# A change to a kernel

A Trainium2 kernel in raw Bass. Each change is traced through the code before it is run; then its result is given, and at the end why.

## The inputs

The reference program's inputs, by name, type and shape:

~~~text
x: float32 [16, 100, 256]
ctx_1024: float32 [16, 361, 256]
mask_Bx1x1xS2_ff1: float32 [16, 1, 1, 361]
L0_xattn_wq: float32 [256, 256]
L0_xattn_bq: float32 [256]
L0_xattn_wk: float32 [256, 256]
L0_xattn_bk: float32 [256]
L0_xattn_wv: float32 [256, 256]
L0_xattn_bv: float32 [256]
L0_xattn_wo: float32 [256, 256]
L0_xattn_bo: float32 [256]
L0_ffn_norm_g: float32 [256]
L0_ffn_norm_b: float32 [256]
L0_ffn_slot_g: float32 [256]
L0_ffn_slot_b: float32 [256]
L0_ffn_scale: float32 [1]
L0_ffn_slot_embeds: float32 [16, 64, 256]
L0_ffn_Wg: float32 [16, 256, 512]
L0_ffn_bg: float32 [16, 512]
L0_ffn_Wu: float32 [16, 256, 512]
L0_ffn_bu: float32 [16, 512]
L0_ffn_Wd: float32 [16, 512, 256]
L0_ffn_bd: float32 [16, 256]
~~~

## The kernel

This version passes the check below. Parts that the changes do not touch are left out, as marked.

~~~python
from contextlib import ExitStack
import concourse.bass as bass
from concourse import mybir
ALU = mybir.AluOpType
ACT = mybir.ActivationFunctionType
AX = mybir.AxisListType
F32 = mybir.dt.float32
F32R = mybir.dt.float32r
BF16 = mybir.dt.bfloat16
F16 = mybir.dt.float16
P = 128
BANK = 512
B, N, S, D = 16, 100, 361, 256
H = 16
HD = D // H
SCALE_INV = HD ** 0.5
MASK_ADD = 1e9
LN_EPS = 1e-5
E, SL, F = 16, 64, 512
PRODUCTS = [(0, 0), (1, 0), (0, 1), (1, 1), (2, 0), (0, 2)]
KQ_LOADS = 2 * len(PRODUCTS) + 1
ROWS_A = HD * len(PRODUCTS) + 3
ROWS_B = ROWS_A + 2
KC, NKC = 121, 3
KLAST = S - KC * (NKC - 1)
HH = H // 2
HB = HH // 2
NHALF = 2 * NKC
NB = 2 * NHALF
NG = H // 2
NBUF = 3
SLOTS = 14
AT = {
    "rows": 0, "max": 0, "maxT": 9, "max_parts": 9,
    "low": 2, "pv": 3,
    "v": (0, 1, 2), "v_hi": (2, 3), "v_res": (2, 3), "v_mid": (3, 4),
    "sum": 0, "att_n": 1, "att": 2, "attT": 4, "attT_out": 5, "y": 6, "x1": 6,
    "k": (5, 8), "k_out": (6, 9), "ln": 3, "xl": 5, "xlT": 7, "xlT_out": 8,
    "q": 9, "q_out": 10, "kq_hi": 11, "kq_res": 11, "kq_mid": 12,
}
OW = 3 * HD + 1
V_GROUPS = [(0, 2), (2, 3)]
def kc_size(j):
    return KC if j < NKC - 1 else KLAST
def at(ap, b):
    v = ap[bass.ds(b, 1)]
    names = " ".join("abcd"[:len(v.shape) - 1])
    return v.rearrange(f"o {names} -> (o {names.split()[0]}) {' '.join(names.split()[1:])}")
def at_mid(t, b):
    return t[:, bass.ds(b, 1), :].rearrange("p o d -> p (o d)")
def v_part(t, r, j0, j1, kn):
    return t[0:kn, j0:j1, :, r * HD:(r + 1) * HD]
def v_heads(t, j0, j1, kn):
    return t[0:kn, j0:j1, :].rearrange("p j (h d) -> p j h d", d=HD)
def v_ps_heads(t, kn):
    return t[0:kn].rearrange("p j (h d) -> p j h d", d=HD)
SC = E * SL // P
SG = SC // 2
BH = B // 2
ROWS = BH * SL
FC = F // P
def bg_col(t, pair, e, c):
    return t[:, 0, bass.ds(2 * pair + e, 1), c]
def bu_col(t, pair, e, c):
    return t[:, 1, bass.ds(2 * pair + e, 1), c]
def attention_phase(nc, ctx, a, keep):
    x, ctxT, mask = a["x"], a["ctxT"], a["mask"]
    x1_all, x_all = keep["x1"], keep["xn"]
    ident = keep["ident"]
    def sb(name, shape, dt):
        return ctx.enter_context(nc.sbuf_tensor(name, shape, dt))
    def sem(name):
        return ctx.enter_context(nc.semaphore(name))
    def banks(name):
        return [ctx.enter_context(nc.psum_tensor(f"{name}{i}", [P, BANK], F32)) for i in range(2)]
    proj, rows_ps, cols_ps, out_ps = banks("at_proj"), banks("at_rows"), banks("at_cols"), banks("at_out")
    k_ps = [t[:, 0:S] for t in proj]
    xlT_ps = proj[0][:, 0:2 * N].rearrange("p (c n) -> p c n", c=2)
    q_ps = proj[0][:, 2 * N:4 * N].rearrange("p (c n) -> p c n", c=2)
    attT_ps = proj[1][:, 0:2 * N].rearrange("p (c n) -> p c n", c=2)
    maxT_ps = rows_ps[0][0:H, S:S + N]
    y_ps = proj[1][0:N, D:2 * D]
    v_ps = [proj[0][:, :].rearrange("p (j d) -> p j d", j=2), proj[1][:, D:2 * D].rearrange("p (j d) -> p j d", j=1)]
    o_ps = [t[0:N, 0:HH * OW].rearrange("p (h w) -> p h w", h=HH) for t in out_ps]
    w = {n: sb(f"w_{n}", [P, 2, D], F32) for n in ("q", "k", "v", "o")}
    bq, bk = sb("bq", [P, 2], F32), sb("bk", [P, 2], F32)
    bv, bo = sb("bv", [N, D], F32), sb("bo", [N, D], F32)
    mask_in, mask_f, mask_r = sb("mask_in", [B, S], F32), sb("mask_f", [B, S], F32), sb("mask_r", [B, S], F32)
    mask_p = sb("mask_p", [B, 3, S], BF16)
    cx = [sb(f"cx{i}", [P, 2, S], F32) for i in range(NBUF)]
    stats, mv, rstd = sb("stats", [N, 6], F32), sb("mv", [N, 2], F32), sb("rstd", [N, 1], F32)
    var_eps, neg_half = sb("var_eps", [N, 1], F32), keep["neg_half"]
    xl, xlT = sb("xl", [N, D], F32), sb("xlT", [P, 2, N], F32)
    kq_f, kq_r = sb("kq_f", [P, 2, S + N], F32), sb("kq_r", [P, 2, S + N], F32)
    kq_p = sb("kq_p", [P, 2, 3, S + N], BF16)
    kq = [sb(f"kq{i}", [ROWS_B, H, S + N], BF16) for i in range(NBUF)]
    v_r = sb("v_r", [KC, NKC, D], F32)
    v3 = [sb(f"v3_{i}", [KC, NKC, H, OW], BF16) for i in range(NBUF)]
    head_max = sb("head_max", [N, H], F32)
    max_p = sb("max_p", [H, 2, N], BF16)
    p_f = [sb(f"p_f{i}", [KC, HH, N], F32) for i in range(NHALF)]
    p_h = [sb(f"p_h{i}", [KC, HH, N], F16) for i in range(NHALF)]
    p_l = [sb(f"p_l{i}", [KC, HH, N], F16) for i in range(NHALF)]
    o_sum, r_den = sb("o_sum", [N, H, HD], F32), sb("r_den", [N, H], F32)
    att_n, att = sb("att_n", [N, H, HD], F32), sb("att", [N, D], F32)
    attT = sb("attT", [P, 2, N], F32)
    kq_dram = [nc.dram_tensor(f"kq_parts{i}", [D, 3, S + N], BF16, kind="Internal").ap() for i in range(NBUF)]
    mask_dram = nc.dram_tensor("mask_parts", [B, 3, S], BF16, kind="Internal").ap()
    max_dram = [nc.dram_tensor(f"max_parts{i}", [2, H, N], BF16, kind="Internal").ap() for i in range(NBUF)]
    w_in = {n: sem(f"w{n}_in") for n in w}
    vec_in, mask_ld = sem("vec_in"), sem("mask_ld")
    mask_step, mask_done, mask_stored = sem("mask_step"), sem("mask_done"), sem("mask_stored")
    rows_set, ones_set = sem("rows_set"), sem("ones_set")
    ctx_in, x_in, base_ready = [sem(f"ctx_in{i}") for i in range(3)], [sem(f"x_in{i}") for i in range(2)], sem("base_ready")
    ln_stats, ln_mv, ln_var, ln_rstd, xl_ready = sem("ln_stats"), sem("ln_mv"), sem("ln_var"), sem("ln_rstd"), sem("xl_ready")
    xlT_done, xlT_ready, q_done, k_done, v_done = sem("xlT_done"), sem("xlT_ready"), sem("q_done"), sem("k_done"), sem("v_done")
    k_f_ready, q_f_ready = sem("k_f_ready"), sem("q_f_ready")
    kq_hi, kq_res, kq_mid, kq_lo = sem("kq_hi"), sem("kq_res"), sem("kq_mid"), sem("kq_lo")
    parts_stored, kq_in = sem("parts_stored"), [sem(f"kq_in{i}") for i in range(NBUF)]
    v_hi, v_res, v_mid, v_lo = sem("v_hi"), sem("v_res"), sem("v_mid"), sem("v_lo")
    s_done, max_ready, maxT_done, max_hi, max_lo = sem("s_done"), sem("max_ready"), sem("maxT_done"), sem("max_hi"), sem("max_lo")
    max_stored, maxrow_in = sem("max_stored"), sem("maxrow_in")
    st_done, p_f_ready, p_hi, p_lo_dve, p_lo_pool, pv_done = (
        sem("st_done"), sem("p_f_ready"), sem("p_hi"), sem("p_lo_dve"), sem("p_lo_pool"), sem("pv_done"))
    osum_ready, rden_ready, attn_ready, att_ready = sem("osum_ready"), sem("rden_ready"), sem("attn_ready"), sem("att_ready")
    attT_done, attT_ready, y_done, x1_ready = sem("attT_done"), sem("attT_ready"), sem("y_done"), sem("x1_ready")
    def steps(eng, step):
        for t in range(-3, 2):
            step(t, t, 0)
        trips = (B - 6) // NBUF
        with eng.Fori(0, trips) as trip:
            for i in range(NBUF):
                step(NBUF * trip + 2 + i, 2 + i, trip)
        for t in range(NBUF * trips + 2, B + 1):
            step(t, t, 0)
    def stages(t):
        return 0 <= t - 1 < B, 0 <= t < B, 0 <= t + 1 < B, 0 <= t + 2 < B, t + 3 < B
    pool_halves = (1, 4)
    dve_halves = [i for i in range(NHALF) if i not in pool_halves]
    def wait_p_lo(eng, b, i):
        if i in pool_halves:
            eng.wait_ge(p_lo_pool, b * len(pool_halves) + pool_halves.index(i) + 1)
        else:
            eng.wait_ge(p_lo_dve, b * len(dve_halves) + dve_halves.index(i) + 1)
    def low_part(eng, e, b, t, i, done):
        kn = kc_size(i // 2)
        e.wait_ge(p_f_ready, NB * b + 2 * i + 2)
        e.wait_ge(p_hi, NB * b + 2 * i + 2)
        if t >= 1:
            e.wait_ge(pv_done, NHALF * (b - 1) + i + 1)
        eng.tensor_tensor(p_l[i][0:kn], p_f[i][0:kn], p_h[i][0:kn], ALU.subtract).then_inc(done, 1)
    waited = keep["waited"]
    block = ctx.enter_context(nc.Block())
    @block.sync
    def _(sp):
        def load_w(n):
            sp.dma_start(w[n][:], a["w" + n].rearrange("(c p) n -> p c n", p=P)).then_inc(w_in[n], 16)
        def load_ctx(n, par, done=ctx_in[2]):
            sp.dma_start(cx[par][:], at(ctxT, n).rearrange("(c p) k -> p c k", p=P)).then_inc(done, 16)
# ... lines 160 to 177 left out
        def step(b, t, trip):
            out, weights, maxima, values, keys = stages(t)
            if maxima:
                m, i = b + 1, (t + 1) % NBUF
                sp.wait_ge(max_hi, m + 1)
# ... lines 183 to 190 left out
            if keys:
                p, i = b + 3, (t + 3) % NBUF
                if weights:
                    sp.wait_ge(st_done, NB * (b + 1))
                sp.dma_start(kq[i][3 * 32:ROWS_A, :, 0:S],
                             at(mask_dram, p).rearrange("r (o k) -> r o k", o=1).broadcast_to([3, H, S])
                             ).then_inc(kq_in[i], 16)
                sp.wait_ge(kq_hi, p + 1)
                sp.wait_ge(kq_mid, p + 1)
                sp.wait_ge(kq_lo, p + 1)
                sp.dma_start(kq_dram[i].rearrange("(c p) r k -> p c r k", p=P), kq_p[:]).then_inc(parts_stored, 16)
                sp.wait_ge(parts_stored, 16 * p + 16)
                by_head = kq_dram[i].rearrange("(h d) r k -> d h r k", d=HD)
                for n, (kp, qp) in enumerate(PRODUCTS):
                    rows = slice(HD * n, HD * n + HD)
                    sp.dma_start(kq[i][rows, :, 0:S], by_head[:, :, kp, 0:S]).then_inc(kq_in[i], 16)
                    sp.dma_start(kq[i][rows, :, S:S + N], by_head[:, :, qp, S:S + N]).then_inc(kq_in[i], 16)
        steps(sp, step)
    @block.gpsimd
    def _(pool):
        def residual(lo, hi):
            nc.gpsimd.tensor_tensor(x1_all[:, lo:hi], x_all[:, lo:hi], bo[:].rearrange("p (o d) -> p o d", o=1).broadcast_to([N, hi - lo, D]),
                                    ALU.add).then_inc(base_ready, 1)
        def step(b, t, trip):
            out, weights, maxima, values, keys = stages(t)
            p, n, m = b + 3, b + 2, b + 1
            if keys:
                pool.wait_ge(ln_mv, p + 1)
                if t >= -2:
                    pool.wait_ge(xl_ready, p)
                pool.sem_inc(waited, 1)
                nc.gpsimd.tensor_scalar(var_eps[:], mv[:, 1:2], LN_EPS, None, ALU.add).then_inc(ln_var, 1)
                pool.wait_ge(ln_var, p + 1)
                nc.gpsimd.tensor_tensor(rstd[:], var_eps[:], neg_half[0:N, :], ALU.pow).then_inc(ln_rstd, 1)
            if weights:
                low_part(nc.gpsimd, pool, b, t, pool_halves[0], p_lo_pool)
            if values:
                for g, (j0, j1) in enumerate(V_GROUPS):
                    kn = KC if j1 < NKC else KLAST
                    pool.wait_ge(v_res, 2 * n + g + 1)
                    pool.wait_ge(v_mid, 2 * n + g + 1)
                    nc.gpsimd.tensor_tensor(v_part(v3[(t + 2) % NBUF], 2, j0, j1, kn), v_heads(v_r, j0, j1, kn),
                                            v_part(v3[(t + 2) % NBUF], 1, j0, j1, kn), ALU.subtract).then_inc(v_lo, 1)
            if weights:
                low_part(nc.gpsimd, pool, b, t, pool_halves[1], p_lo_pool)
            if keys:
                pool.wait_ge(kq_res, p + 1)
                pool.wait_ge(kq_mid, p + 1)
                if t >= -2:
                    pool.wait_ge(parts_stored, 16 * p)
                nc.gpsimd.tensor_tensor(kq_p[:, :, 2, :], kq_r[:], kq_p[:, :, 1, :], ALU.subtract).then_inc(kq_lo, 1)
            if t == -3:
                pool.wait_ge(vec_in, 64)
                pool.wait_ge(x_in[0], 16)
                residual(0, 4)
            if t == -2:
                pool.wait_ge(x_in[1], 16)
                residual(4, B)
        steps(pool, step)
    @block.vector
    def _(dve):
        for i in range(NBUF):
            dve.memset(kq[i][3 * 32:ROWS_B, :, :], 1.0).then_inc(rows_set, 1)
            dve.memset(v3[i][:, :, :, 3 * HD:OW], 1.0).then_inc(ones_set, 1)
        dve.wait_ge(mask_ld, 16)
        nc.vector.tensor_scalar(mask_f[:], mask_in[:], -1.0, MASK_ADD * SCALE_INV, ALU.add, ALU.mult).then_inc(mask_step, 1)
        dve.wait_ge(mask_step, 1)
        nc.vector.tensor_copy(mask_p[:, 0, :], mask_f[:]).then_inc(mask_step, 1)
        dve.wait_ge(mask_step, 2)
        nc.vector.tensor_tensor(mask_r[:], mask_f[:], mask_p[:, 0, :], ALU.subtract).then_inc(mask_step, 1)
        dve.wait_ge(mask_step, 3)
        nc.vector.tensor_copy(mask_p[:, 1, :], mask_r[:]).then_inc(mask_step, 1)
        dve.wait_ge(mask_step, 4)
        nc.vector.tensor_tensor(mask_p[:, 2, :], mask_r[:], mask_p[:, 1, :], ALU.subtract).then_inc(mask_done, 1)
        def step(b, t, trip):
            out, weights, maxima, values, keys = stages(t)
            p, n, m = b + 3, b + 2, b + 1
            def head_maxima(h):
                dve.wait_ge(s_done, H * m + h + 1)
                if h == 0 and t >= 0:
                    dve.wait_ge(maxT_done, m)
                nc.vector.tensor_reduce(head_max[:, h:h + 1], rows_ps[h % 2][0:N, 0:S], AX.X, ALU.max).then_inc(max_ready, 1)
            def value_rest(g):
                j0, j1 = V_GROUPS[g]
                kn = KC if j1 < NKC else KLAST
                dve.wait_ge(v_hi, 2 * n + g + 1)
                if t >= -1:
                    dve.wait_ge(v_lo, 2 * n)
                nc.vector.tensor_tensor(v_heads(v_r, j0, j1, kn), v_ps_heads(v_ps[g], kn),
                                        v_part(v3[(t + 2) % NBUF], 0, j0, j1, kn), ALU.subtract).then_inc(v_res, 1)
            for s in range(SLOTS):
                if maxima and s - AT["max"] in range(NG):
                    head_maxima(2 * (s - AT["max"]))
                    head_maxima(2 * (s - AT["max"]) + 1)
                for i in dve_halves:
                    if weights and s == AT["low"] + 2 * i:
                        low_part(nc.vector, dve, b, t, i, p_lo_dve)
                if s == AT["ln"] and keys:
                    dve.wait_ge(x_in[0 if t < 1 else 1], 16)
                    if t >= -2:
                        dve.wait_ge(ln_rstd, p)
                    nc.vector.bn_stats(stats[:], at_mid(x_all, p)).then_inc(ln_stats, 1)
                    dve.wait_ge(ln_stats, p + 1)
                    dve.sem_inc(waited, 1)
                    nc.vector.bn_aggr(mv[:], stats[:]).then_inc(ln_mv, 1)
                if s == AT["xl"] and keys:
                    dve.wait_ge(ln_rstd, p + 1)
                    if t >= -2:
                        dve.wait_ge(xlT_done, p)
                    nc.vector.tensor_scalar(xl[:], at_mid(x_all, p), mv[:, 0:1], rstd[:], ALU.subtract, ALU.mult).then_inc(xl_ready, 1)
                if s == AT["sum"] and out:
                    dve.wait_ge(pv_done, NHALF * b)
                    if t >= 2:
                        dve.wait_ge(attn_ready, b - 1)
                    for g in range(2):
                        hs = slice(HH * g, HH * g + HH)
                        nc.vector.tensor_reduce(o_sum[:, hs, :], o_ps[g][:, :, 0:3 * HD].rearrange("p h (r d) -> p h d r", r=3),
                                                AX.X, ALU.add).then_inc(osum_ready, 1)
                        nc.vector.reciprocal(r_den[:, hs], o_ps[g][:, :, 3 * HD]).then_inc(rden_ready, 1)
                if s == AT["att_n"] and out:
                    dve.wait_ge(osum_ready, 2 * b)
                    dve.wait_ge(rden_ready, 2 * b)
                    if t >= 2:
                        dve.wait_ge(att_ready, b - 1)
                    nc.vector.tensor_tensor(att_n[:], o_sum[:], r_den[:].rearrange("p (h o) -> p h o", o=1).broadcast_to([N, H, HD]),
                                            ALU.mult).then_inc(attn_ready, 1)
                if s == AT["att"] and out:
                    dve.wait_ge(attn_ready, b)
                    dve.wait_ge(vec_in, 64)
                    if t >= 2:
                        dve.wait_ge(attT_done, b - 1)
                    nc.vector.tensor_tensor(att[:], att_n[:].rearrange("p h d -> p (h d)"), bv[:], ALU.add).then_inc(att_ready, 1)
                if s == AT["kq_res"] and keys:
                    dve.wait_ge(kq_hi, p + 1)
                    if t >= -2:
                        dve.wait_ge(kq_lo, p)
                    nc.vector.tensor_tensor(kq_r[:], kq_f[:], kq_p[:, :, 0, :], ALU.subtract).then_inc(kq_res, 1)
                if s == AT["x1"] and out:
                    dve.wait_ge(y_done, b)
                    dve.wait_ge(base_ready, 2)
                    nc.vector.tensor_tensor(at_mid(x1_all, b - 1), y_ps, at_mid(x1_all, b - 1), ALU.add).then_inc(x1_ready, 1)
                if s == AT["max_parts"] and maxima:
                    dve.wait_ge(maxT_done, m + 1)
                    if t >= 0:
                        dve.wait_ge(max_stored, 16 * m)
                    nc.vector.tensor_scalar(max_p[:, 0, :], maxT_ps, -1.0, None, ALU.mult).then_inc(max_hi, 1)
                    dve.wait_ge(max_hi, m + 1)
                    nc.vector.scalar_tensor_tensor(max_p[:, 1, :], maxT_ps, -1.0, max_p[:, 0, :], ALU.mult, ALU.subtract).then_inc(max_lo, 1)
                for g in range(2):
                    if s == AT["v_res"][g] and values:
                        value_rest(g)
        steps(dve, step)
    @block.scalar
    def _(act):
        act.dma_start(mask_in[:], mask).then_inc(mask_ld, 16)
        act.wait_ge(vec_in, 64)
        def step(b, t, trip):
            out, weights, maxima, values, keys = stages(t)
            p, n, m = b + 3, b + 2, b + 1
            def keys_out(c):
                act.wait_ge(k_done, 2 * p + c + 1)
                if t >= -2:
                    act.wait_ge(kq_res, p)
                nc.scalar.activation(kq_f[:, c, 0:S], k_ps[c], ACT.Identity, bias=bk[:, c:c + 1]).then_inc(k_f_ready, 1)
            def value_hi(g):
                j0, j1 = V_GROUPS[g]
                kn = KC if j1 < NKC else KLAST
                act.wait_ge(v_done, 2 * n + g + 1)
                if t >= 1:
                    act.wait_ge(pv_done, NHALF * b)
                nc.scalar.activation(v_part(v3[(t + 2) % NBUF], 0, j0, j1, kn), v_ps_heads(v_ps[g], kn), ACT.Copy).then_inc(v_hi, 1)
            def value_mid(g):
                j0, j1 = V_GROUPS[g]
                kn = KC if j1 < NKC else KLAST
                act.wait_ge(v_res, 2 * n + g + 1)
                nc.scalar.activation(v_part(v3[(t + 2) % NBUF], 1, j0, j1, kn), v_heads(v_r, j0, j1, kn), ACT.Copy).then_inc(v_mid, 1)
            for s in range(SLOTS):
                if weights and s < NB:
                    i, kn = s // 2, kc_size(s // 4)
                    src = cols_ps[s % 2][0:kn, 0:HB * N].rearrange("p (h n) -> p h n", n=N)
                    hs = slice(HB * (s % 2), HB * (s % 2) + HB)
                    act.wait_ge(st_done, NB * b + s + 1)
                    if t >= 1:
                        wait_p_lo(act, b - 1, i)
                        act.wait_ge(pv_done, NHALF * (b - 1) + i + 1)
                    nc.scalar.activation(p_f[i][0:kn, hs], src, ACT.Exp, scale=1.0 / SCALE_INV).then_inc(p_f_ready, 1)
                    nc.scalar.activation(p_h[i][0:kn, hs], src, ACT.Exp, scale=1.0 / SCALE_INV).then_inc(p_hi, 1)
                if keys:
                    if s in AT["k_out"]:
                        keys_out(AT["k_out"].index(s))
                    if s == AT["xlT_out"]:
                        act.wait_ge(xlT_done, p + 1)
                        if t >= -2:
                            act.wait_ge(q_done, p)
                        nc.scalar.activation(xlT[:], xlT_ps, ACT.Copy).then_inc(xlT_ready, 1)
                    if s == AT["q_out"]:
                        act.wait_ge(q_done, p + 1)
                        for c in range(2):
                            nc.scalar.activation(kq_f[:, c, S:S + N], q_ps[:, c, :], ACT.Identity, bias=bq[:, c:c + 1]).then_inc(q_f_ready, 1)
                    if s == AT["kq_hi"]:
                        act.wait_ge(k_f_ready, 2 * p + 2)
                        act.wait_ge(q_f_ready, 2 * p + 2)
                        if t >= -2:
                            act.wait_ge(parts_stored, 16 * p)
                        nc.scalar.activation(kq_p[:, :, 0, :], kq_f[:], ACT.Copy).then_inc(kq_hi, 1)
                    if s == AT["kq_mid"]:
                        act.wait_ge(kq_res, p + 1)
                        nc.scalar.activation(kq_p[:, :, 1, :], kq_r[:], ACT.Copy).then_inc(kq_mid, 1)
                if out and s == AT["attT_out"]:
                    act.wait_ge(attT_done, b)
                    if t >= 2:
                        act.wait_ge(y_done, b - 1)
                    nc.scalar.activation(attT[:], attT_ps, ACT.Copy).then_inc(attT_ready, 1)
                if values:
                    for g in range(2):
                        if s == AT["v_hi"][g]:
                            value_hi(g)
                        if s == AT["v_mid"][g]:
                            value_mid(g)
        steps(act, step)
    @block.tensor
    def _(pe):
        pe.wait_ge(keep["ident_set"], 2)
        pe.wait_ge(rows_set, NBUF)
        pe.wait_ge(ones_set, NBUF)
        def step(b, t, trip):
            out, weights, maxima, values, keys = stages(t)
            p, n, m = b + 3, b + 2, b + 1
            def scores(h):
                if h == 0:
                    turn = trip + (t + 1) // NBUF
                    pe.wait_ge(kq_in[(t + 1) % NBUF], 16 * KQ_LOADS * (turn + 1))
                    if t >= 0:
                        pe.wait_ge(max_lo, m)
                if h >= 2 or t >= 0:
                    pe.wait_ge(max_ready, H * m + h - 1)
                k = kq[(t + 1) % NBUF]
                nc.tensor.matmul(rows_ps[h % 2][0:N, 0:S], k[0:ROWS_A, h, S:S + N], k[0:ROWS_A, h, 0:S],
                                 start=True, stop=True).then_inc(s_done, 1)
            def scores_t(u):
                j, kn = u // 4, kc_size(u // 4)
                if u == 0:
                    pe.wait_ge(maxrow_in, 16 * (b + 1))
                if u >= 2 or t >= 1:
                    pe.wait_ge(p_f_ready, NB * b + u - 1)
                    pe.wait_ge(p_hi, NB * b + u - 1)
                for e in range(HB):
                    h = (u % 4) * HB + e
                    mm = nc.tensor.matmul(cols_ps[u % 2][0:kn, e * N:e * N + N], kq[t % NBUF][0:ROWS_B, h, j * KC:j * KC + kn],
                                          kq[t % NBUF][0:ROWS_B, h, S:S + N], start=True, stop=True)
                mm.then_inc(st_done, 1)
            def weighted(i):
                j, kn = i // 2, kc_size(i // 2)
                if i == 0:
                    pe.wait_ge(v_lo, 2 * b + 2)
                    pe.wait_ge(v_mid, 2 * b + 2)
                    if t >= 1:
                        pe.wait_ge(osum_ready, 2 * b)
                        pe.wait_ge(rden_ready, 2 * b)
                wait_p_lo(pe, b, i)
                for e in range(HH):
                    h = (i % 2) * HH + e
                    for part, pt in enumerate((p_h, p_l)):
                        mm = nc.tensor.matmul(o_ps[i % 2][:, e, :], pt[i][0:kn, e, :], v3[t % NBUF][0:kn, j, h, :],
                                              start=(j == 0 and e == 0 and part == 0), stop=(j == NKC - 1 and part == 1),
                                              skip_group_check=True)
                mm.then_inc(pv_done, 1)
            def keys_proj(c):
                if c == 0:
                    if t == -3:
                        pe.wait_ge(w_in["k"], 16)
                    if t < -1:
                        pe.wait_ge(ctx_in[t + 3], 16)
                    else:
                        pe.wait_ge(ctx_in[2], 16 * (p - 1))
                if c == 1 and out:
                    pe.wait_ge(x1_ready, b)
                elif values:
                    pe.wait_ge(v_hi, 2 * n + c + 1)
                    pe.wait_ge(v_res, 2 * n + c + 1)
                cx_p = cx[(t + 3) % NBUF]
                for kc in range(2):
                    mm = nc.tensor.matmul(k_ps[c], w["k"][:, kc, c * P:(c + 1) * P], cx_p[:, kc, :], start=(kc == 0), stop=(kc == 1))
                mm.then_inc(k_done, 1)
            def values_proj(j):
                g = 0 if j < V_GROUPS[0][1] else 1
                kn = kc_size(j)
                if j == 0:
                    if t == -2:
                        pe.wait_ge(w_in["v"], 16)
                    pe.wait_ge(q_f_ready, 2 * n + 2)
                if g == 1:
                    pe.wait_ge(k_f_ready, 2 * n + 2)
                cx_n = cx[(t + 2) % NBUF]
                for kc in range(2):
                    mm = nc.tensor.matmul(v_ps[g][0:kn, j - V_GROUPS[g][0], :], cx_n[:, kc, j * KC:j * KC + kn], w["v"][:, kc, :],
                                          start=(kc == 0), stop=(kc == 1))
                if j == V_GROUPS[g][1] - 1:
                    mm.then_inc(v_done, 1)
            if weights:
                scores_t(0)
                scores_t(1)
            for s in range(SLOTS):
                if maxima and s - AT["rows"] in range(NG):
                    scores(2 * (s - AT["rows"]))
                    scores(2 * (s - AT["rows"]) + 1)
                if weights and s + 2 < NB:
                    scores_t(s + 2)
                if keys:
                    if s in AT["k"]:
                        keys_proj(AT["k"].index(s))
                    if s == AT["xlT"]:
                        pe.wait_ge(xl_ready, p + 1)
                        pe.wait_ge(k_f_ready, 2 * p + 1)
                        for c in range(2):
                            mm = nc.tensor.transpose(xlT_ps[:, c, :], xl[:, c * P:(c + 1) * P], ident[0:N, 0:N])
                        mm.then_inc(xlT_done, 1)
                    if s == AT["q"]:
                        if t == -3:
                            pe.wait_ge(w_in["q"], 16)
                        pe.wait_ge(xlT_ready, p + 1)
                        for c in range(2):
                            for kc in range(2):
                                mm = nc.tensor.matmul(q_ps[:, c, :], w["q"][:, kc, c * P:(c + 1) * P], xlT[:, kc, :], start=(kc == 0), stop=(kc == 1))
                        mm.then_inc(q_done, 1)
                if out:
                    if s == AT["attT"]:
                        pe.wait_ge(att_ready, b)
                        if values:
                            pe.wait_ge(v_hi, 2 * n + 2)
                            pe.wait_ge(v_res, 2 * n + 2)
                        else:
                            pe.wait_ge(x1_ready, b - 1)
                        for c in range(2):
                            mm = nc.tensor.transpose(attT_ps[:, c, :], att[:, c * P:(c + 1) * P], ident[0:N, 0:N])
                        mm.then_inc(attT_done, 1)
                    if s == AT["y"]:
                        if t == 1:
                            pe.wait_ge(w_in["o"], 16)
                        pe.wait_ge(attT_ready, b)
                        for kc in range(2):
                            mm = nc.tensor.matmul(y_ps, attT[:, kc, :], w["o"][:, kc, :], start=(kc == 0), stop=(kc == 1))
                        mm.then_inc(y_done, 1)
                if values and s in AT["v"]:
                    values_proj(AT["v"].index(s))
                if maxima:
                    if s == AT["maxT"]:
                        pe.wait_ge(max_ready, H * (m + 1))
                        nc.tensor.transpose(maxT_ps, head_max[:], ident[0:N, 0:N]).then_inc(maxT_done, 1)
                if weights and s - AT["pv"] in range(0, 2 * NHALF, 2):
                    weighted((s - AT["pv"]) // 2)
        steps(pe, step)
def routing_phase(nc, ctx, a, keep):
    x1_all, xn_all, ident, neg_half = keep["x1"], keep["xn"], keep["ident"], keep["neg_half"]
    combine_dram, dispatch_dram = keep["combine_dram"], keep["dispatch_dram"]
    def sb(name, shape, dt):
        return ctx.enter_context(nc.sbuf_tensor(name, shape, dt))
    def sem(name):
        return ctx.enter_context(nc.semaphore(name))
    def psum(name, shape):
        return ctx.enter_context(nc.psum_tensor(name, shape, F32))
    bank_x = psum("rt_x", [P, BANK])
    logits = psum("rt_logits", [P, 2, BANK])
    slot_ps = psum("rt_slot", [P, 2, BANK])
    comb_ps = psum("rt_comb", [P, 2, BANK])
    xnT_ps = bank_x[:, 0:2 * N].rearrange("p (c n) -> p c n", c=2)
    seT_ps = bank_x[:, 0:2 * P].rearrange("p (c s) -> p c s", c=2)
    slot_in = [sb(f"slot_in{i}", [P, D], F32) for i in range(2)]
    slot_g, slot_b = sb("slot_g", [P, D], F32), sb("slot_b", [P, D], F32)
    norm_g, norm_b = sb("norm_g", [N, D], F32), sb("norm_b", [N, D], F32)
    scale = sb("scale", [P, 1], F32)
    st_s, mv_s, ve_s, rs_s = sb("st_s", [P, 6], F32), sb("mv_s", [P, 2], F32), sb("ve_s", [P, 1], F32), sb("rs_s", [P, 1], F32)
    se_n, se_g, se = sb("se_n", [P, D], F32), sb("se_g", [P, D], F32), sb("se", [P, D], F32)
    se_b = sb("se_b", [P, D], F32)
    seT = sb("seT", [P, 2, E * SL], F32)
    st, mv, ve, rs = sb("rt_st", [N, 6], F32), sb("rt_mv", [N, 2], F32), sb("rt_ve", [N, 1], F32), sb("rt_rs", [N, 1], F32)
    st2, mv2, ve2, rs2 = sb("rt_st2", [N, 6], F32), sb("rt_mv2", [N, 2], F32), sb("rt_ve2", [N, 1], F32), sb("rt_rs2", [N, 1], F32)
    y1, y2, y3, xn = (sb(f"rt_{n}", [N, D], F32) for n in ("y1", "y2", "y3", "xn"))
    xn_kept = sem("xn_kept")
    xnT = sb("rt_xnT", [P, 2, N], F32)
    neg_max, z_tok, rz_tok = sb("neg_max", [N, 1], F32), sb("z_tok", [N, 1], F32), sb("rz_tok", [N, 1], F32)
    e_comb, comb_n = sb("e_comb", [N, E * SL], F32), sb("comb_n", [N, E * SL], F32)
    l_sb = sb("l_sb", [N, E * SL], F32)
    neg_max_s, z_slot, rz_slot = sb("neg_max_s", [P, SC], F32), sb("z_slot", [P, SC], F32), sb("rz_slot", [P, SC], F32)
    e_disp, disp_n = sb("e_disp", [P, SC, N], F32), sb("disp_n", [P, SC, N], F32)
    combT = sb("combT", [P, SC, N], F32)
    dispT = sb("dispT", [N, E * SL], F32)
    par_in, slot_ld = sem("par_in"), [sem(f"slot_ld{i}") for i in range(2)]
    ss_stats, ss_mv, ss_ve, ss_rs, ss_n, ss_g, ss_b, ss_ready = (sem("ss_" + n) for n in
                                                                   ("stats", "mv", "ve", "rs", "n", "g", "b", "ready"))
    seT_done, seT_ready = sem("seT_done"), sem("seT_ready")
    l1_stats, l1_mv, l1_ve, l1_rs, l1_ready = (sem("l1_" + n) for n in ("stats", "mv", "ve", "rs", "ready"))
    l2_stats, l2_mv, l2_ve, l2_rs, l2_n, l2_g, xn_ready = (sem("l2_" + n) for n in ("stats", "mv", "ve", "rs", "n", "g", "ready"))
    xnT_done, xnT_ready, logits_done = sem("xnT_done"), sem("xnT_ready"), sem("logits_done")
    tokmax_ready, ecomb_ready, ztok_ready, lcopy_ready, rz_ready, combn_ready = (
        sem(n) for n in ("tokmax_ready", "ecomb_ready", "ztok_ready", "lcopy_ready", "rz_ready", "combn_ready"))
    lT_done, slotmax_ready, edisp_ready, rzs_ready, dispn_ready = (
        sem(n) for n in ("lT_done", "slotmax_ready", "edisp_ready", "rzs_ready", "dispn_ready"))
    combT_done, combT_ready, comb_stored = sem("combT_done"), sem("combT_ready"), sem("comb_stored")
    dispT_done, dispT_ready, disp_stored = sem("dispT_done"), sem("dispT_ready"), sem("disp_stored")
    def batches(eng, step):
        step(-1, False, False, True)
        step(0, False, True, True)
        with eng.Fori(1, B - 1) as b:
            step(b, True, True, True)
        step(B - 1, True, True, False)
    waited = keep["waited"]
    block = ctx.enter_context(nc.Block())
    @block.sync
    def _(sp):
        for t, n, rows in ((slot_g, "slot_g", P), (slot_b, "slot_b", P), (norm_g, "norm_g", N), (norm_b, "norm_b", N), (scale, "scale", P)):
            sp.dma_start(t[:], a[n].partition_broadcast(rows)).then_inc(par_in, 16)
        slots = a["slot_embeds"].rearrange("(j two) s d -> j (two s) d", two=2)
        for i in range(2):
            sp.dma_start(slot_in[i][:], slots[i]).then_inc(slot_ld[i], 16)
        with sp.Fori(0, SC // 2 - 1) as u:
            for i in range(2):
                sp.wait_ge(ss_n, 2 * u + i + 1)
                sp.sem_inc(waited, 1)
                sp.dma_start(slot_in[i][:], at(slots, 2 * u + i + 2)).then_inc(slot_ld[i], 16)
        def step(b, prev, cur, nxt):
            if cur:
                sp.wait_ge(combT_ready, 2 * b + 2)
                sp.dma_start(combine_dram[:, :, bass.ds(b, 1), :].rearrange("j p o n -> p j (o n)"), combT[:]).then_inc(comb_stored, 16)
                sp.wait_ge(dispT_ready, 2 * b + 2)
                sp.dma_start(dispatch_dram[:, :, bass.ds(b, 1), :].rearrange("j n o s -> n j (o s)"),
                             dispT[:].rearrange("n (j s) -> n j s", j=SC)).then_inc(disp_stored, 16)
        batches(sp, step)
        sp.wait_ge(comb_stored, 16 * B)
        sp.wait_ge(disp_stored, 16 * B)
    @block.gpsimd
    def _(pool):
        pool.wait_ge(par_in, 80)
        nc.gpsimd.tensor_tensor(se_b[:], slot_b[:], scale[:].broadcast_to([P, D]), ALU.mult).then_inc(ss_b, 1)
        def slot_rstd(j, first):
            pool.wait_ge(ss_mv, j + 1)
            pool.sem_inc(waited, 1)
            nc.gpsimd.tensor_scalar(ve_s[:], mv_s[:, 1:2], LN_EPS, None, ALU.add).then_inc(ss_ve, 1)
            pool.wait_ge(ss_ve, j + 1)
            if not first:
                pool.wait_ge(ss_n, j)
            nc.gpsimd.tensor_tensor(rs_s[:], ve_s[:], neg_half[:], ALU.pow).then_inc(ss_rs, 1)
# ... lines 633 to 654 left out
    def _(dve):
# ... lines 656 to 680 left out
        def step(b, prev, cur, nxt):
            n = b + 1
            if cur:
                dve.wait_ge(logits_done, b + 1)
                nc.vector.tensor_reduce(neg_max[:], logits[0:N, :, :].rearrange("p a b -> p (a b)"), AX.X, ALU.max, negate=True).then_inc(tokmax_ready, 1)
            if nxt:
                xb = at_mid(x1_all, n)
# ... lines 688 to 706 left out
            if cur:
                for g in range(2):
                    dve.wait_ge(lT_done, 2 * b + g + 1)
                    nc.vector.tensor_reduce(neg_max_s[:, SG * g:SG * g + SG], slot_ps[:, g, 0:SG * N].rearrange("p (j n) -> p j n", j=SG),
                                            AX.X, ALU.max, negate=True).then_inc(slotmax_ready, 1)
            if nxt:
                dve.wait_ge(l2_rs, n + 1)
# ... lines 714 to 780 left out
        def slot_transpose(j, first):
            pe.wait_ge(ss_ready, j + 1)
            if not first:
                pe.wait_ge(seT_ready, j)
            for c in range(2):
                mm = nc.tensor.transpose(seT_ps[:, c, :], se[:, c * P:(c + 1) * P], ident[:])
            mm.then_inc(seT_done, 1)
# ... lines 788 to 833 left out
def expert_phase(nc, ctx, a, keep, out):
    acc, xn_all = keep["x1"], keep["xn"]
    combine_dram, dispatch_dram = keep["combine_dram"], keep["dispatch_dram"]
    def sb(name, shape, dt):
        return ctx.enter_context(nc.sbuf_tensor(name, shape, dt))
    def sem(name):
        return ctx.enter_context(nc.semaphore(name))
    def psum(name, shape):
        return ctx.enter_context(nc.psum_tensor(name, shape, F32))
# ... lines 843 to 873 left out
    def pairs(eng, step):
        step(0, True, False)
        with eng.Fori(1, E // 2 - 1) as pair:
            step(pair, False, False)
        step(E // 2 - 1, False, True)
# ... lines 879 to 882 left out
        def step(pair, first, last):
            for h in range(2):
                for e in range(2):
                    u = 4 * pair + 2 * h + e
                    sp.wait_ge(eo_ready, 2 * u + 2)
                    sp.sem_inc(waited, 1)
                    if not first:
                        sp.wait_ge(comb_done, 4 * (2 * pair + h - 1))
                    dst = eo_pair[h][e * SL:(e + 1) * SL].rearrange("s (t two) d -> s t two d", two=2)
                    for odd in range(2):
                        sp.dma_start(dst[:, :, odd, :], eo[e][odd * SL:(odd + 1) * SL]).then_inc(eo_moved[h][e], 16)
# ... lines 894 to 899 left out
        def load_gate_up(e, pair):
            ex = 2 * pair + e
            pool.dma_start(wgu[e][:, :, 0, :], at(wg_d, ex)).then_inc(wgu_in[e], 16)
            pool.dma_start(wgu[e][:, :, 1, :], at(wu_d, ex)).then_inc(wgu_in[e], 16)
        def load_down(e, pair):
            ex = 2 * pair + e
            pool.dma_start(wd[e][:], at(wd_d, ex)).then_inc(wd_in[e], 16)
            pool.dma_start(bd[e][:], a["bd"][bass.ds(ex, 1), :].rearrange("o d -> (o d)").partition_broadcast(P)).then_inc(wd_in[e], 16)
# ... lines 908 to 934 left out
    def slots_round(r):
        return r // 2, range(4 * (r % 2), 4 * (r % 2) + 4)
# ... lines 937 to 939 left out
        def slots_lo(hs, h, r):
            m, bs = slots_round(r)
            dve.wait_ge(sh_ready, 4 * hs + r + 1)
            dst = slot_l[h][:, m, :, bs[0]:bs[-1] + 1, :].rearrange("p e b s -> p b e s")
            hi = slot_h[h][:, m, :, bs[0]:bs[-1] + 1, :].rearrange("p e b s -> p b e s").bitcast(F32)
            nc.vector.tensor_tensor(dst, mix_ps[r % 2][:, :].rearrange("p (b e s) -> p b e s", b=4, e=2), hi, ALU.subtract).then_inc(sl_ready, 1)
        def weights_lo(e, pair):
            dve.wait_ge(wh_ready[e], pair + 1)
            nc.vector.tensor_tensor(wgu_l[e][:], wgu[e][:], wgu_h[e][:].bitcast(F32), ALU.subtract).then_inc(wl_ready[e], 1)
        def combine_add(hs, h, r, start):
            dve.wait_ge(comb_done, 4 * hs + r + 1)
            if not (h == 0 and r == 0 and start):
                dve.wait_ge(acc_ready, 4 * hs + r)
            dst = acc[:, BH * h + 2 * r:BH * h + 2 * r + 2, :]
            nc.vector.tensor_tensor(dst, mix_ps[1 - r % 2][0:N, :].rearrange("p (b d) -> p b d", b=2), dst, ALU.add).then_inc(acc_ready, 1)
# ... lines 955 to 994 left out
        def slots_hi(hs, h, r, first):
            m, bs = slots_round(r)
            act.wait_ge(slots_done, 4 * hs + r + 1)
            if not first:
                act.wait_ge(up_done, FC * (2 * hs - 2))
            dst = slot_h[h][:, m, :, bs[0]:bs[-1] + 1, :].rearrange("p e b s -> p b e s")
            nc.scalar.activation(dst, mix_ps[r % 2][:, :].rearrange("p (b e s) -> p b e s", b=4, e=2), ACT.Copy).then_inc(sh_ready, 1)
        def weights_hi(e, pair):
            act.wait_ge(wgu_in[e], 32 * pair + 32)
            nc.scalar.activation(wgu_h[e][:], wgu[e][:], ACT.Copy).then_inc(wh_ready[e], 1)
# ... lines 1005 to 1028 left out
        def slots(hs, h, r):
            m, bs = slots_round(r)
            for i, j in enumerate(bs):
                b = BH * h + j
                mm = nc.tensor.matmul(mix_ps[r % 2][:, i * P:(i + 1) * P], xn_all[:, b, m * P:(m + 1) * P], disp[:, b, :], start=True, stop=True)
            mm.then_inc(slots_done, 1)
        def combine(hs, h, r):
            for i in range(2):
                j = 2 * r + i
                mm = nc.tensor.matmul(mix_ps[1 - r % 2][0:N, i * D:(i + 1) * D], comb[:, BH * h + j, :], eo_pair[h][:, j, :], start=True, stop=True)
            mm.then_inc(comb_done, 1)
# ... lines 1040 to 1102 left out
def build(nc, a, out):
    with ExitStack() as ctx:
        keep = {
            "x1": ctx.enter_context(nc.sbuf_tensor("x1", [N, B, D], F32)),
            "xn": ctx.enter_context(nc.sbuf_tensor("xn", [N, B, D], F32)),
            "ident": ctx.enter_context(nc.sbuf_tensor("ident", [P, P], F32)),
            "neg_half": ctx.enter_context(nc.sbuf_tensor("neg_half", [P, 1], F32)),
            "ident_set": ctx.enter_context(nc.semaphore("ident_set")),
            "waited": ctx.enter_context(nc.semaphore("waited")),
            "combine_dram": nc.dram_tensor("combine", [SC, P, B, N], F32, kind="Internal").ap(),
            "dispatch_dram": nc.dram_tensor("dispatch", [SC, N, B, P], F32, kind="Internal").ap(),
        }
        zero_set = ctx.enter_context(nc.semaphore("zero_set"))
        with nc.Block() as block:
            @block.gpsimd
            def _(pool):
                ident = keep["ident"]
                pool.memset(keep["neg_half"][:], -0.5).then_inc(keep["ident_set"], 1)
                pool.memset(ident[:], 0.0).then_inc(zero_set, 1)
                pool.wait_ge(zero_set, 1)
                pool.affine_select(out=ident[:], in_=ident[:], compare_op=ALU.not_equal, fill=1.0, base=0,
                                   pattern=[[-1, P]], channel_multiplier=1).then_inc(keep["ident_set"], 1)
# ... lines 1125 to 1129 left out
def kernel(**inputs):
# ... lines 1131 to 1133 left out
    def arr(name):
        return np.asarray(inputs[name])
# ... lines 1136 to 1149 left out
    a = {n[3:]: nc.dram_tensor(n, v.shape, mybir.dt.from_np(v.dtype), kind="ExternalInput").ap() for n, v in arrays.items()}
    out = nc.dram_tensor("out_x", (B, N, D), F32, kind="ExternalOutput").ap()
# ... lines 1152 to 1155 left out
~~~

## The check

Each version is built for the chip and then run in the instruction-level simulator with its race detector on. The run must end, and the outputs must be finite and agree with the reference within bounds. A version can fail by a data race, a semaphore race, a deadlock, NaN or inf, wrong values, a read of memory that it has not written, or a refusal by the build. The simulator fills memory that was never written with NaN and refuses most reads of bytes that still belong to an earlier tile. The race detector takes semaphore waits and drains, with what follows from them, as order. Queue order serves between TensorE's matmuls and transposes, except in the row-tile case below; on another engine it does not order a compute instruction's write after an earlier compute instruction's read, whatever the distance. It also counts as data races, when nothing orders them, two engines on one PSUM bank and 32-partition quadrant, reads included; two matmuls from different row tiles of one tiling mode into one bank and quadrant; and two Pool instructions in which different Q7 cores both read or both write the same 16 partitions, the cores being counted from each operand's start partition. A wait on an engine's compute instruction covers its earlier compute instructions. Most reads of SBUF or PSUM bytes last written under another tensor's name are refused, padding included.

## Change 1, to the kernel above

~~~diff
--- before.py
+++ after.py
@@ -29,14 +29,14 @@
 NB = 2 * NHALF
 NG = H // 2
 NBUF = 3
-SLOTS = 14
+SLOTS = 17
 AT = {
-    "rows": 0, "max": 0, "maxT": 9, "max_parts": 9,
-    "low": 2, "pv": 3,
-    "v": (0, 1, 2), "v_hi": (2, 3), "v_res": (2, 3), "v_mid": (3, 4),
-    "sum": 0, "att_n": 1, "att": 2, "attT": 4, "attT_out": 5, "y": 6, "x1": 6,
-    "k": (5, 8), "k_out": (6, 9), "ln": 3, "xl": 5, "xlT": 7, "xlT_out": 8,
-    "q": 9, "q_out": 10, "kq_hi": 11, "kq_res": 11, "kq_mid": 12,
+    "rows": 0, "max": 0, "heads": 3, "maxT": 6, "max_parts": 6,
+    "cols": 2, "exp": 2, "low": 4, "pv": 5,
+    "v": (0, 1, 1), "v_hi": (2, 2), "v_res": (3, 3), "v_mid": (4, 4),
+    "sum": 0, "att_n": 1, "att": 1, "attT": 4, "attT_out": 5, "y": 6, "x1": 7,
+    "k": (6, 8), "k_out": (7, 9), "ln": 3, "xl": 5, "xlT": 8, "xlT_out": 9,
+    "q": 10, "q_out": 11, "kq_hi": 12, "kq_res": 13, "kq_mid": 14,
 }
 OW = 3 * HD + 1
 V_GROUPS = [(0, 2), (2, 3)]
@@ -279,9 +279,9 @@
                 nc.vector.tensor_tensor(v_heads(v_r, j0, j1, kn), v_ps_heads(v_ps[g], kn),
                                         v_part(v3[(t + 2) % NBUF], 0, j0, j1, kn), ALU.subtract).then_inc(v_res, 1)
             for s in range(SLOTS):
-                if maxima and s - AT["max"] in range(NG):
-                    head_maxima(2 * (s - AT["max"]))
-                    head_maxima(2 * (s - AT["max"]) + 1)
+                for h in range(H):
+                    if maxima and s == AT["max"] + h // AT["heads"]:
+                        head_maxima(h)
                 for i in dve_halves:
                     if weights and s == AT["low"] + 2 * i:
                         low_part(nc.vector, dve, b, t, i, p_lo_dve)
@@ -365,19 +365,21 @@
                 act.wait_ge(v_res, 2 * n + g + 1)
                 nc.scalar.activation(v_part(v3[(t + 2) % NBUF], 1, j0, j1, kn), v_heads(v_r, j0, j1, kn), ACT.Copy).then_inc(v_mid, 1)
             for s in range(SLOTS):
-                if weights and s < NB:
-                    i, kn = s // 2, kc_size(s // 4)
-                    src = cols_ps[s % 2][0:kn, 0:HB * N].rearrange("p (h n) -> p h n", n=N)
-                    hs = slice(HB * (s % 2), HB * (s % 2) + HB)
-                    act.wait_ge(st_done, NB * b + s + 1)
+                u = s - AT["exp"]
+                if weights and u in range(NB):
+                    i, kn = u // 2, kc_size(u // 4)
+                    src = cols_ps[u % 2][0:kn, 0:HB * N].rearrange("p (h n) -> p h n", n=N)
+                    hs = slice(HB * (u % 2), HB * (u % 2) + HB)
+                    act.wait_ge(st_done, NB * b + u + 1)
                     if t >= 1:
                         wait_p_lo(act, b - 1, i)
                         act.wait_ge(pv_done, NHALF * (b - 1) + i + 1)
                     nc.scalar.activation(p_f[i][0:kn, hs], src, ACT.Exp, scale=1.0 / SCALE_INV).then_inc(p_f_ready, 1)
                     nc.scalar.activation(p_h[i][0:kn, hs], src, ACT.Exp, scale=1.0 / SCALE_INV).then_inc(p_hi, 1)
                 if keys:
-                    if s in AT["k_out"]:
-                        keys_out(AT["k_out"].index(s))
+                    for c in range(2):
+                        if s == AT["k_out"][c]:
+                            keys_out(c)
                     if s == AT["xlT_out"]:
                         act.wait_ge(xlT_done, p + 1)
                         if t >= -2:
@@ -487,18 +489,16 @@
                                           start=(kc == 0), stop=(kc == 1))
                 if j == V_GROUPS[g][1] - 1:
                     mm.then_inc(v_done, 1)
-            if weights:
-                scores_t(0)
-                scores_t(1)
             for s in range(SLOTS):
-                if maxima and s - AT["rows"] in range(NG):
-                    scores(2 * (s - AT["rows"]))
-                    scores(2 * (s - AT["rows"]) + 1)
-                if weights and s + 2 < NB:
-                    scores_t(s + 2)
+                for h in range(H):
+                    if maxima and s == AT["rows"] + h // AT["heads"]:
+                        scores(h)
+                if weights and s - AT["cols"] in range(NB):
+                    scores_t(s - AT["cols"])
                 if keys:
-                    if s in AT["k"]:
-                        keys_proj(AT["k"].index(s))
+                    for c in range(2):
+                        if s == AT["k"][c]:
+                            keys_proj(c)
                     if s == AT["xlT"]:
                         pe.wait_ge(xl_ready, p + 1)
                         pe.wait_ge(k_f_ready, 2 * p + 1)
@@ -531,8 +531,9 @@
                         for kc in range(2):
                             mm = nc.tensor.matmul(y_ps, attT[:, kc, :], w["o"][:, kc, :], start=(kc == 0), stop=(kc == 1))
                         mm.then_inc(y_done, 1)
-                if values and s in AT["v"]:
-                    values_proj(AT["v"].index(s))
+                for j in range(NKC):
+                    if values and s == AT["v"][j]:
+                        values_proj(j)
                 if maxima:
                     if s == AT["maxT"]:
                         pe.wait_ge(max_ready, H * (m + 1))
~~~

### Trace

1. Diff hunks in order.
   - Constants: `SLOTS` 14 to 17; new `AT` keys `heads`, `cols`, `exp`; most stages move. No buffer, shape or semaphore is declared or resized.
   - Vector: `head_maxima(h)` runs three heads a slot (`rows_ps`, `head_max`, `max_ready`).
   - Scalar: the Exp pair is indexed by `u = s - AT["exp"]` (`cols_ps`, `p_f`, `p_h`); `keys_out` is chosen by a loop over `c`.
   - Tensor: the two `scores_t` calls before the loop go away and all twelve run at `s - AT["cols"]`; `scores` goes three a slot; `keys_proj` is chosen by a loop.
   - Tensor: `values_proj(j)` is chosen by a loop, because `"v": (0, 1, 1)` repeats a slot.

2. Does every stage still run once? With `h // 3`, heads 0-2 fall in slot 0 and head 15 in slot 5. `scores_t` and Exp take slots 2..13. `weighted` takes 5,7,..,15. Vector low parts (halves 0,2,3,5) take 4,8,10,14. The last is 15, below 17. `values_proj(1)` and `(2)` both run in slot 1, where `.index` would have lost the second. `value_hi` and `value_mid` use equality per `g`, so (2,2) and (4,4) run both. All counts per step are unchanged, so the thresholds 16*m, 12*b, 6*b hold.

3. Queue orders in a middle step (t=5).
   - PE: s0 scores 0-2, v0; s1 scores 3-5, v1, v2; s2 scores 6-8, st0; s3 9-11, st1; s4 12-14, st2, attT; s5 15, st3, pv0; s6 st4, k0, y, maxT; s7 st5, pv1; s8 st6, k1, xlT; s9 st7, pv2; s10 st8, q; s11 st9, pv3; s12 st10; s13 st11, pv4; s15 pv5.
   - Vector: s0 heads 0-2, sum; s1 heads 3-5, att_n, att; s3 heads 9-11, ln, value_rest 0 and 1; s4 heads, low0; s5 head 15, xl; s6 max_parts; s7 x1; s8 low2; s10 low3; s13 kq_res; s14 low5.
   - Scalar: s2 exp0, value_hi 0 and 1; s4 exp2, value_mid; s5 exp3, attT_out; s7 exp5, k_out0; s9 exp7, k_out1, xlT_out; s11 exp9, q_out; s12 exp10, kq_hi; s13 exp11; s14 kq_mid.
   - Pool: rstd, low1, v_lo, low4, kq_lo.

4. Can these wait in a circle? PE s4 attT needs `att_ready` (Vector s1) and `v_res` 2n+2 (Vector s3), which needs `v_hi` (Scalar s2, after exp0 and so st0, PE s2). pv0 needs low0 (Vector s4), from exp0 and exp1 and heads 12-14, all issued earlier on PE. y at s6 needs attT_out, Scalar s5 after exp3, which needs st3 at PE s5. maxT needs head 15 (Vector s5), which precedes xl. k1 at s8 needs x1 (Vector s7), which needs y and, by queue, max_parts after maxT at s6. xlT needs xl (Vector s5, with Pool's rstd from ln at s3) and k_out0 (Scalar s7). q at s10 needs Scalar s9, whose k_out1 needs k1 at s8. pv1 needs Pool low1, after exp2 and exp3. kq_res (s13) needs kq_hi (s12); low5 needs exp11 at Scalar s13, fed by PE s13; pv4 there needs Pool low4, fed by exp8 and exp9. Every edge points to an earlier point. The circle does not form.

5. First trips. t=-3 runs only keys: k0, k1, xlT, q with no values wait. t=-1 runs scores with `max_ready` waits only for h>=2. t=0 runs st0 and st1 without reuse waits, since both `cols_ps` banks are fresh. st0 waits `maxrow_in` 16, whose source is max_parts at t=-1 slot 6. The sync queue reaches that before its t=-1 keys block. Last trips: t=12 is the last with keys, t=13 the last with values, t=15 weights plus out, t=16 out. At t=14 attT takes the `pe.wait_ge(x1_ready, b - 1)` branch.

6. Bank proj0 holds k0, xlT, q and v_ps[0]. Could v0 at slot 0 overwrite q while Scalar reads it? `pe.wait_ge(q_f_ready, 2 * n + 2)` covers both q copies. k0 at s6 waits `v_hi` and `v_res` at 2n+1, the Scalar and Vector readers. xlT waits `k_f_ready` 2p+1; q waits `xlT_ready`. The Scalar and Vector reads of one v bank are ordered by `dve.wait_ge(v_hi, 2 * n + g + 1)`. v0 and v1 share the bank with a `start` each, but v0's sum is complete first; by the Trainium skill's PSUM page the flag clears bits, not data.

7. Bank proj1 holds k1, attT, y, v_ps[1], and here the order moved most: v2 at s1, attT s4, y s6, x1 s7, k1 s8. v2 waits `k_f_ready` 2n+2, and the previous k1 had waited `x1_ready`, so the old y read is covered too. attT waits `v_hi` and `v_res` 2n+2. y waits `attT_ready`. k1 with `out` waits `x1_ready` b; without `out` (t=-2..0) it takes the `elif` and waits 2n+2. At t=13, v2 finds k_f from p=15 at t=12, and t=14's attT waits for x1 of 13. Closed on each branch.

8. rows_ps: scores(h) waits `max_ready` H*m+h-1, that is, head h-2, the same bank. maxT (rows_ps[0], columns 361:461) waits all sixteen; the next scores(0) waits `max_lo` m. cols_ps: st u waits Exp u-2 on both `p_f_ready` and `p_hi`; st0 at t>=1 waits 12b-1, the prior step's Exp 10. out_ps: weighted(0) waits `osum_ready` and `rden_ready` 2b. Three heads per slot changes pacing only.

9. The removed block carried the `maxrow_in` wait, formerly before scores(0) and now at PE s2. Could the next load's increments meet this wait? The load for m+1 follows `sp.wait_ge(max_hi, m + 1)`. That needs maxT, in PE order after st0. The wait precedes the increments, so no semaphore race appears. The key reload of `kq[t % 3]` still waits `st_done` 12(b+1).

10. SBUF reuse with moved stages: att_n and att share slot 1, with `attn_ready` b between them; att_n's rewrite waits `att_ready` b-1. att waits `attT_done` b-1, xl `xlT_done` p, xlT `q_done` p, attT `y_done` b-1. kq_f waits `kq_res` p, kq_p `parts_stored` 16p, kq_r `kq_lo` p, v_r `v_lo` 2n, v3 `pv_done` 6b. Exp waits both the low part and pv of the previous step. bn_aggr overwrites mv after the `ln_stats` wait, which covers the earlier xl. Each hazard has an explicit wait, none relying on slot distance.

11. The context loads lie in left-out lines (160-177, 183-190). Did the order visible to them change? If a load follows max_hi, the question is whether k0's `ctx_in` wait still precedes it: in slot 6 the `keys` block comes before maxT, so it does. v0..v2 are earlier than before. k1 now follows maxT, but it reads `cx[(t + 3) % NBUF]`, the youngest context, which the next load should not replace. This is a small residual doubt.

12. Forecast: no printed access lost its wait, and no cycle forms. The riskiest new access is k1 into proj1 right after y moved against x1, closed by `pe.wait_ge(x1_ready, b)`. The expected outcome is a pass, with only the unprinted context loads as doubt.

Verdict before the run: it passes the check (chance of passing: 90 in 100).

### Result

The version passed the check.

## Why change 1 passed

A near version deadlocked:

~~~text
DeadlockException: Deadlock detected!
simulate(): machine quiescent with 10 timeline(s) still parked — deadlock:
  Core 0: ACT waits for PE, PE waits for ACT.
  The program has branches, so an instruction said to be still to come may never run.
  Core 0: ACT is stuck at I-1921 (Activation, kernel.py:361): v_done (Sem129) is 1 and must be >= 2. PE I-3064 (Matmult, kernel.py:487) would add 1, but comes 19 instructions after I-3037, where PE is stuck; 8 more instructions would add to it.
[cut]
~~~

From that version to this one:

~~~diff
--- before.py
+++ after.py
@@ -378,6 +378,7 @@
                     nc.scalar.activation(p_h[i][0:kn, hs], src, ACT.Exp, scale=1.0 / SCALE_INV).then_inc(p_hi, 1)
                 if keys:
-                    if s in AT["k_out"]:
-                        keys_out(AT["k_out"].index(s))
+                    for c in range(2):
+                        if s == AT["k_out"][c]:
+                            keys_out(c)
                     if s == AT["xlT_out"]:
                         act.wait_ge(xlT_done, p + 1)
@@ -496,6 +497,7 @@
                     scores_t(s - AT["cols"])
                 if keys:
-                    if s in AT["k"]:
-                        keys_proj(AT["k"].index(s))
+                    for c in range(2):
+                        if s == AT["k"][c]:
+                            keys_proj(c)
                     if s == AT["xlT"]:
                         pe.wait_ge(xl_ready, p + 1)
@@ -530,6 +532,7 @@
                             mm = nc.tensor.matmul(y_ps, attT[:, kc, :], w["o"][:, kc, :], start=(kc == 0), stop=(kc == 1))
                         mm.then_inc(y_done, 1)
-                if values and s in AT["v"]:
-                    values_proj(AT["v"].index(s))
+                for j in range(NKC):
+                    if values and s == AT["v"][j]:
+                        values_proj(j)
                 if maxima:
                     if s == AT["maxT"]:
~~~

The easiest place to break is the repeated slot in `"v": (0, 1, 1)`. Key and value projections had been picked with `.index(s)`, which returns the first match, so in slot 1 it yields 1 and `values_proj(2)` is never issued. The passing version uses `for j in range(NKC):` with `if values and s == AT["v"][j]:`, which runs both 1 and 2 there.

The near version shows the cost. `v_done` is incremented only where `j == V_GROUPS[g][1] - 1`, at j = 1 and j = 2. With j = 2 lost, each values step adds 1 instead of 2. At t = -2, n = 0, `value_hi(1)` waits for `2 * n + g + 1` = 2 and finds 1, exactly the ACT line of the message. PE I-3064, which would add 1, lies behind PE's own stop at I-3037. That stop is likely `keys_proj(1)`, which needs `v_hi` 2 from the parked ACT; the printed part of the message does not name its wait.

Before the change, `"v": (0, 1, 2)` had distinct slots, which protected the same lookup. The rule comes from the code; the message confirms the count. The other moved stages keep their semaphore waits. The pass settles nothing about a chip.

The trace in hindsight. Step 2 decided it: `.index` "would have lost the second".

False steps:
- Step 7, "here the order moved most": the proj1 order v2, attT, y, x1, k1 is the same before and after; v2 went from slot 2 to 1 and x1 from 6 to 7.
- Step 9, "The load for m+1": with m = b + 1, `sp.wait_ge(max_hi, m + 1)` waits for batch m's maxima, since batch 0 gives count 1. The order argued still holds.

Step 12 ranked k1 into proj1 as the riskiest access, not the repeated slot. Nor is that access "new": k1 already wrote proj1 in slot 8, after y in slot 6, before the change.

Step 11, and the load in step 9, rested on left-out lines; step 11's claim about the context loads was a guess. The pass settles that doubt for the simulator.

To carry over. When a stage table gains a repeated slot, check every lookup that maps the slot back to work: `.index` runs only the first match, so count the increments per step against the waits.
